# A change to a kernel

A Trainium2 kernel in raw Bass. Each change is traced through the code before it is run; then its result is given, and at the end why.

## The inputs

From the reference program:

~~~python
kernel_name = 'mk_vit_tower_d1_tok_img256_r4_5ad12a'
~~~

The reference program's inputs, by name, type and shape:

~~~text
x: float32 [2, 64, 64, 64]
L0_tok_bases: float32 [64, 3]
L0_tok_W_spline: float32 [64, 192]
L0_tok_b_spline: float32 [64]
L0_tok_W_base: float32 [64, 64]
L0_tok_b_base: float32 [64]
L0_attn_g: float32 []
L0_attn_W_uv: float32 [64, 384]
L0_attn_b_uv: float32 [384]
L0_attn_gamma: float32 [2, 128]
L0_attn_beta: float32 [2, 128]
L0_attn_W_o: float32 [128, 64]
L0_attn_b_o: float32 [64]
L0_ffn_ln1_w: float32 [64]
L0_ffn_ln2_w: float32 [64]
L0_ffn_wq: float32 [64, 64]
L0_ffn_wk: float32 [32, 64]
L0_ffn_wv: float32 [32, 64]
L0_ffn_wo: float32 [64, 64]
L0_ffn_router_w: float32 [8, 64]
L0_ffn_w1: float32 [8, 170, 64]
L0_ffn_w2: float32 [8, 64, 170]
L0_ffn_w3: float32 [8, 170, 64]
~~~

## The kernel

This version passes the check below. Parts that the changes do not touch are left out, as marked.

~~~python
from contextlib import ExitStack
import numpy as np
import concourse.bass as bass
from concourse import mybir
F32 = mybir.dt.float32
F32R = mybir.dt.float32r
BF16 = mybir.dt.bfloat16
ALU = mybir.AluOpType
ACT = mybir.ActivationFunctionType
AX = mybir.AxisListType
P = 128
BATCH, SEQ, C = 2, 4096, 64
TILES = BATCH * SEQ // P
BT = SEQ // P
CH = 512
CT = CH // P
CHUNKS = SEQ // CH
GH = 128
NH, NKV, HD = 4, 2, 16
QKV = (NH + 2 * NKV) * HD
ROPED = (NH + NKV) * HD
Q_PARTS = (0, 0, 1, 0, 2, 1)
K_PARTS = (0, 1, 0, 2, 0, 1)
STACK = len(Q_PARTS) * HD
SHIFT = 3
VW = 32
NE, TOPK, EHID = 8, 2, 170
HIDDEN = NE * EHID
HM = -(-HIDDEN // P)
LN_EPS, RMS_EPS, NORM_EPS = 1e-5, 1e-6, 1e-5
def bcast(ap, axis, n):
    a = ap.unsqueeze(axis)
    shape = list(a.shape)
    shape[axis] = n
    return a.broadcast_to(shape)
class Chain:
    def __init__(self, eng, sem):
        self.eng, self.sem, self.n, self.base = eng, sem, 0, None
    def then(self, ins):
        ins.then_inc(self.sem, 1)
        self.n += 1
    def ready(self):
        self.eng.wait_ge(self.sem, self.n if self.base is None else self.base + self.n)
    def enter(self, base):
        self.outer, self.base, self.n = self.n, base, 0
    def leave(self, per, times):
        assert self.n == per, self.n
        self.base, self.n = None, self.outer + per * times
# ... lines 49 to 51 left out
    def sb(self, name, shape, dt=F32):
        return self.ctx.enter_context(self.nc.sbuf_tensor(f"{self.tag}.{name}", shape, dt))
    def ps(self, name, shape, dt=F32):
        return self.ctx.enter_context(self.nc.psum_tensor(f"{self.tag}.{name}", shape, dt))
    def sem(self, name):
        return self.ctx.enter_context(self.nc.semaphore(f"{self.tag}.{name}"))
def token_embedding(nc, d, H, XC, scale):
# ... lines 59 to 61 left out
    with ExitStack() as ctx:
# ... lines 63 to 96 left out
        def _(act):
# ... lines 98 to 103 left out
            for b in range(BATCH):
                act.wait_ge(x_in[b], 32)
                with act.Fori(0, STEPS // 2) as i:
                    for j in range(2):
                        act.wait_ge(feat_free, 2 * i + (STEPS * b + j + 1))
                        for f in range(2):
                            act.activation(feat[:, j, f, :], x2[:, b, bass.ds(i * (2 * W) + j * W, W)],
# ... lines 111 to 115 left out
        def _(pe):
            pe.sem_inc(feat_free, 2)
            pe.wait_ge(weights_in, 80)
            with pe.Fori(0, BATCH * STEPS // 2) as i:
# ... lines 120 to 131 left out
        def _(pool):
            for b in range(BATCH):
                with pool.Fori(0, STEPS // 2) as i:
                    for j in range(2):
                        pool.wait_ge(sigmoids_made, 4 * i + (2 * STEPS * b + 2 * j + 1))
                        pool.tensor_tensor(feat[0:C, j, 0, :], feat[0:C, j, 0, :],
                                           x2[0:C, b, bass.ds(i * (2 * W) + j * W, W)],
                                           ALU.mult).then_inc(silu_made, 1)
        @block.vector
        def _(dve):
# ... lines 142 to 146 left out
            with dve.Fori(0, BATCH * STEPS // 2) as i:
                for j in range(2):
                    dve.wait_ge(h_ready, 2 * i + (j + 1))
                    dve.tensor_tensor(H[:, bass.ds(i * (2 * WT) + j * WT, WT), :],
                                      pH[:, j, :].rearrange("p (t c) -> p t c", c=C),
                                      bcast(bias[:], 1, WT), ALU.add).then_inc(h_free, 1)
# ... lines 153 to 159 left out
            chain.then(dve.tensor_tensor(norm[:], root[:, 1, :], inv[:], ALU.mult))
# ... lines 161 to 165 left out
            chain.then(dve.scalar_tensor_tensor(out=scale[:], in0=norm[:], scalar=g[:, 0:1], in1=inv[:],
                                                op0=ALU.mult, op1=ALU.mult))
            chain.ready()
def centre(dve, chain, H, XC, square, sums, mean, var):
    chain.then(dve.tensor_reduce(sums[:], H[:], AX.X, ALU.add))
    chain.ready()
    chain.then(dve.tensor_scalar(mean[:], sums[:], 1.0 / C, None, ALU.mult))
    chain.ready()
    chain.then(dve.tensor_tensor(XC[:], H[:], bcast(mean[:], 2, C), ALU.subtract))
    chain.ready()
    chain.then(dve.tensor_tensor(square[:], XC[:], XC[:], ALU.mult))
# ... lines 177 to 179 left out
    chain.then(dve.tensor_scalar(var[:], sums[:], 1.0 / C, None, ALU.mult))
def split_weights(dve, chain, raw, hi, lo):
    chain.then(dve.tensor_copy(hi, raw))
    chain.ready()
    chain.then(dve.tensor_tensor(lo, raw, hi.bitcast(F32), ALU.subtract))
def split_rows(dve, chain, src, pair):
    chain.then(dve.tensor_copy(pair[:, :, 0:C].bitcast(F32R), src))
    chain.ready()
    chain.then(dve.tensor_tensor(pair[:, :, C:2 * C], src, pair[:, :, 0:C], ALU.subtract))
def gated_attention(nc, d, H, XC, scale, ident):
    PAIRS = BT // 2
    AHEAD = 3
    SLOTS = 4
    LASTQ = CHUNKS - 1
    with ExitStack() as ctx:
# ... lines 195 to 201 left out
        warm = m.sb("warm", [P, 1])
# ... lines 203 to 205 left out
        pair = m.sb("pair", [P, CT, 2 * C])
# ... lines 207 to 210 left out
        Vhi = m.sb("Vhi", [P, BT, GH], F32R)
        Vlo = m.sb("Vlo", [P, BT, GH], F32R)
# ... lines 213 to 227 left out
        pair_made = m.sem("pair_made")
        xT_ready = m.sem("xT_ready")
# ... lines 230 to 254 left out
        pool_chain = m.sem("pool_chain")
# ... lines 256 to 266 left out
        def _(pe):
            def gated_wait(sem, value):
                pe.wait_ge(sem, value)
                pe.sem_inc(pe_gate, 1)
            pe.wait_ge(weights_in, 96)
            pe.wait_ge(split_done, 1)
            with pe.Fori(0, BATCH) as b:
                n0 = b * CHUNKS
                def turn(c):
                    gated_wait(pair_made, n0 + c + 1)
                    gated_wait(xT_made, n0 + c + 1)
                    for t in range(CT):
                        last = pe.transpose(pT[:, t * P:(t + 1) * P], pair[:, t, :], ident[:])
                    last.then_inc(xT_ready, 1)
# ... lines 281 to 297 left out
                with pe.Fori(0, LASTQ) as c:
# ... lines 299 to 301 left out
                project_base_u(LASTQ)
                project_v(LASTQ)
# ... lines 304 to 307 left out
                def scores(qb, p):
                    gated_wait(relu_made, (n0 + qb) * PAIRS + (p + 1))
                    qs = slice(qb * CH, (qb + 1) * CH) if isinstance(qb, int) else bass.ds(qb * CH, CH)
                    for j in range(2):
                        kt = slice((2 * p + j) * P, (2 * p + j + 1) * P)
# ... lines 313 to 346 left out
                with pe.Fori(0, LASTQ) as qb:
                    query_block(qb, False)
                query_block(LASTQ, True)
        @block.scalar
        def _(act):
            def gated_wait(sem, value):
                act.wait_ge(sem, value)
                act.sem_inc(act_gate, 1)
# ... lines 355 to 358 left out
            with act.Fori(0, BATCH) as b:
                act.activation(warm[:], cols[:, 0:1], ACT.Silu)
                with act.Fori(0, CHUNKS) as c:
# ... lines 362 to 367 left out
                    act.activation(uT[:, bass.ds(c * CH, CH)], pU, ACT.Silu, bias=bcol[:, 0:1]).then_inc(u_made, 1)
                    gated_wait(q_made, n + 2)
                    act.activation(qhi[:, bass.ds(c * CH, CH)], q, ACT.Copy).then_inc(qhi_made, 1)
# ... lines 371 to 374 left out
                    act.activation(Vhi[:, bass.ds(c * CT, CT), :], vs, ACT.Copy).then_inc(vhi_made, 1)
                with act.Fori(0, CHUNKS * PAIRS // SLOTS) as i:
# ... lines 377 to 386 left out
        def _(pool):
# ... lines 388 to 391 left out
            pool.tensor_tensor(H[:], H[:], bcast(bo[:], 1, TILES), ALU.add).then_inc(bo_added, 1)
            with pool.Fori(0, BATCH) as b:
                with pool.Fori(0, CHUNKS) as c:
                    chain.enter((b * CHUNKS + c) * 2)
                    pool.wait_ge(base_made, b * CHUNKS + c + 1)
                    pool.sem_inc(pool_gate, 1)
                    chain.then(pool.tensor_scalar(k, base, gb[:, 1:2], gb[:, 3:4], ALU.mult, ALU.add))
                    chain.ready()
                    hi = khi[:, bass.ds(c * CH, CH)]
                    chain.then(pool.tensor_copy(hi, k))
                    chain.ready()
                    pool.tensor_tensor(klo[:, bass.ds(c * CH, CH)], k, hi.bitcast(F32),
                                       ALU.subtract).then_inc(k_made, 1)
                    chain.leave(2, 0)
        @block.vector
        def _(dve):
            chain = Chain(dve, dve_chain)
            def gated_wait(sem, value):
                dve.wait_ge(sem, value)
                dve.sem_inc(dve_gate, 1)
            for credit, many in ((vb_made, 1), (q_made, 1), (vlo_made, 1), (xT_made, 1), (lo_made, 4), (gated_made, 1), (h_made, 1)):
                dve.sem_inc(credit, many)
            dve.sem_inc(xT_ready, 1)
# ... lines 415 to 421 left out
            with dve.Fori(0, BATCH) as b:
                n0 = b * CHUNKS
                def split(c):
                    chain.enter((n0 + c) * 2 + SPLITS)
                    tiles = bass.ds(b * BT + c * CT, CT)
                    chain.then(dve.tensor_tensor(xn[:], XC[:, tiles, :], bcast(scale[:, tiles], 2, C), ALU.mult))
                    gated_wait(xT_ready, n0 + c + 1)
                    chain.ready()
                    chain.then(dve.tensor_copy(pair[:, :, 0:C].bitcast(F32R), xn[:]))
                    chain.ready()
                    dve.tensor_tensor(pair[:, :, C:2 * C], xn[:], pair[:, :, 0:C],
                                      ALU.subtract).then_inc(pair_made, 1)
                    chain.leave(2, 0)
                def take_rows(c):
                    gated_wait(xT_ready, n0 + c + 2)
                    gated_wait(v_ready, n0 + c)
                    dve.tensor_copy(xT, pT).then_inc(xT_made, 1)
                def operands(c):
                    gated_wait(base_made, n0 + c + 1)
                    gated_wait(qlo_made, n0 + c + 1)
                    dve.tensor_scalar(q, base, gb[:, 0:1], gb[:, 2:3], ALU.mult, ALU.add).then_inc(q_made, 1)
                    gated_wait(v_ready, n0 + c + 1)
                    gated_wait(vs_made, n0 + c + 1)
                    dve.tensor_tensor(vb, pV.rearrange("p (t c) -> p t c", c=GH), bcast(bv[:], 1, CT),
                                      ALU.add).then_inc(vb_made, 1)
                def remainders(c):
                    gated_wait(qhi_made, n0 + c + 1)
                    own = bass.ds(c * CH, CH) if not isinstance(c, int) else slice(c * CH, (c + 1) * CH)
                    dve.tensor_tensor(qlo[:, own], q, qhi[:, own].bitcast(F32), ALU.subtract).then_inc(qlo_made, 1)
                    gated_wait(vhi_made, n0 + c + 1)
                    own = bass.ds(c * CT, CT) if not isinstance(c, int) else slice(c * CT, (c + 1) * CT)
                    dve.tensor_tensor(Vlo[:, own, :], vs, Vhi[:, own, :].bitcast(F32),
                                      ALU.subtract).then_inc(vlo_made, 1)
                split(0)
                take_rows(0)
                split(1)
                operands(0)
                with dve.Fori(1, LASTQ) as c:
                    take_rows(c)
                    split(c + 1)
                    remainders(c - 1)
                    operands(c)
                take_rows(LASTQ)
                remainders(LASTQ - 1)
                operands(LASTQ)
                remainders(LASTQ)
                def remainder(qb, p):
                    g = (n0 + qb) * PAIRS + p
                    gated_wait(hi_made, g + 1)
                    for j in range(2):
                        half = attn[:, p % 2, j * CH:(j + 1) * CH]
                        dve.tensor_tensor(half, half, half, ALU.mult).then_inc(squared, 1)
                    gated_wait(pairs_summed, g + (1 + SLOTS - 2))
                    for j in range(2):
                        own = slice(j * CH, (j + 1) * CH)
                        gated_wait(squared, 2 * g + (j + 1))
                        dve.tensor_tensor(attn_lo[:, p % 2, own], attn[:, p % 2, own],
                                          attn_hi[:, p % SLOTS, own].bitcast(F32), ALU.subtract).then_inc(lo_made, 1)
                def gate(qb):
                    gated_wait(pairs_summed, (n0 + qb) * PAIRS + (PAIRS + SLOTS))
                    own = bass.ds(qb * CH, CH) if not isinstance(qb, int) else slice(qb * CH, (qb + 1) * CH)
                    dve.scalar_tensor_tensor(out=gated[:], in0=pO[:], scalar=1.0 / GH, in1=uT[:, own],
                                             op0=ALU.mult, op1=ALU.mult).then_inc(gated_made, 1)
                def add_y(qb):
                    gated_wait(y_ready, n0 + qb + 1)
                    tiles = bass.ds(b * BT + qb * CT, CT)
                    dve.tensor_tensor(H[:, tiles, :], pY[:, 0:CT * C].rearrange("p (t c) -> p t c", c=C),
                                      H[:, tiles, :], ALU.add).then_inc(h_made, 1)
# ... lines 490 to 500 left out
                with dve.Fori(0, LASTQ) as qb:
                    query_block(qb, False)
                query_block(LASTQ, True)
def normed_input(nc, H, XC, X2, inv_rms):
    with ExitStack() as ctx:
# ... lines 506 to 524 left out
        def _(dve):
            chain = Chain(dve, dve_chain)
            centre(dve, chain, H, XC, square, sums, mean, var)
            chain.ready()
            dve.tensor_scalar(shifted[:], var[:], LN_EPS, None, ALU.add).then_inc(shifted_made, 1)
            dve.wait_ge(root_made, 1)
            chain.then(dve.reciprocal(inv[:], root[:]))
            chain.ready()
            chain.then(dve.tensor_tensor(X2[:], XC[:], bcast(inv[:], 2, C), ALU.mult))
            chain.then(dve.tensor_tensor(ms[:], var[:], inv[:], ALU.mult))
            chain.ready()
            chain.then(dve.tensor_tensor(ms[:], ms[:], inv[:], ALU.mult))
            chain.ready()
            dve.tensor_scalar(shifted[:], ms[:], RMS_EPS, None, ALU.add).then_inc(shifted_made, 1)
            dve.wait_ge(root_made, 2)
            chain.then(dve.reciprocal(inv_rms[:], root[:]))
# ... lines 541 to 546 stand in the diff
    with ExitStack() as ctx:
        m = Scope(nc, ctx, "ca")
        wraw = m.sb("wraw", [P, QKV])
        whi = m.sb("whi", [P, QKV], F32R)
        wlo = m.sb("wlo", [P, QKV], F32R)
        woraw = m.sb("woraw", [P, C])
# ... lines 553 to 558 stand in the diff
        pair = m.sb("pair", [P, CT, 2 * C])
        xT = m.sb("xT", [P, CH], F32R)
        direct = m.sb("direct", [P, CT, NH + NKV, HD])
        turned = m.sb("turned", [P, CT, NH + NKV, HD])
        QK = m.sb("QK", [P, BT, ROPED])
        KS = m.sb("KS", [P, CT, NKV, STACK], BF16)
        QS = m.sb("QS", [P, 2, CT, NH, STACK], BF16)
        rest = m.sb("rest", [P, CT, NH, HD])
        KT = m.sb("KT", [STACK + SHIFT, NKV, SEQ], BF16)
        QT = m.sb("QT", [STACK + SHIFT, 3, NH, CH], BF16)
        VA = m.sb("VA", [P, BT, NKV, VW])
        VS = m.sb("VS", [P, CT, NKV, VW])
        zeros = m.sb("zeros", [P, CH], BF16)
        probs = m.sb("probs", [P, 2, NH, CH])
        peaks = m.sb("peaks", [P, CT, NH, CHUNKS])
        peak = m.sb("peak", [P, CT, NH])
        left = m.sb("left", [P, CT, NH])
        shift = m.sb("shift", [P, CT, NH, SHIFT + 1], BF16)
        oT = m.sb("oT", [P, CH])
        inv = m.sb("inv", [P, CT, NH])
        y = m.sb("y", [P, CT, C])
        ypair = m.sb("ypair", [P, CT, 2 * C])
        yT = m.sb("yT", [P, CH], F32R)
        pS = m.ps("pS", [P, 2, 512])
        pM = m.ps("pM", [P, 4, 512])
        pO = m.ps("pO", [P, 512])
        pX = m.ps("pX", [P, 512])
        pK, pT, pQ = pM[:, 0, :].bitcast(BF16), pM[:, 2, :], pM[:, 3, :]
# ... lines 587 to 598 stand in the diff
        qs_made = m.sem("qs_made")
        qT_ready = m.sem("qT_ready")
        qT_made = m.sem("qT_made")
        raw_ready = m.sem("raw_ready")
        raw_free = m.sem("raw_free")
        shift_made = m.sem("shift_made")
        shiftT_ready = m.sem("shiftT_ready")
        shiftT_made = m.sem("shiftT_made")
        vs_made = m.sem("vs_made")
        scores_ready = m.sem("scores_ready")
        probs_made = m.sem("probs_made")
        weighed = m.sem("weighed")
        o_copied = m.sem("o_copied")
        oT_ready = m.sem("oT_ready")
# ... lines 613 to 618 left out
        pool_chain = m.sem("pool_chain")
# ... lines 620 to 630 left out
        def _(pe):
            def gated_wait(sem, value):
                pe.wait_ge(sem, value)
                pe.sem_inc(pe_gate, 1)
            pe.sem_inc(qT_ready, 4)
            pe.sem_inc(weighed, CT)
            pe.sem_inc(xT_ready, 1)
# ... lines 638 to 641 left out
            with pe.Fori(0, BATCH) as b:
                s0 = b * FULL
                def turn_rows(n):
                    gated_wait(pair_made, n + 1)
                    gated_wait(xT_made, n + 1)
                    for t in range(CT):
                        last = pe.transpose(pT[:, t * P:(t + 1) * P], pair[:, t, :], ident[:])
                    last.then_inc(xT_ready, 1)
# ... lines 650 to 657 left out
                def turn_keys(n):
                    gated_wait(ks_made, n + 1)
                    gated_wait(kT_made, n + 1)
                    for kv in range(NKV):
                        for t in range(CT):
                            col = (kv * CT + t) * P
                            last = pe.transpose(pK[0:STACK, col:col + P], KS[:, t, kv, :], identb[:])
                    last.then_inc(kT_ready, 1)
# ... lines 666 to 668 left out
                with pe.Fori(1, CHUNKS) as c:
# ... lines 670 to 672 left out
                turn_keys(n0 + LASTQ)
                gated_wait(kT_made, (b + 1) * CHUNKS + 1)
                gated_wait(v_made, (b + 1) * CHUNKS + 1)
                def turn_queries(qb, half):
                    n = b * CHUNKS + qb
                    gated_wait(qs_made, n + 1)
                    gated_wait(qT_made, 2 * n + half + 1)
                    bank = pX[:].bitcast(BF16)
                    for h in range(2):
                        for t in range(CT):
                            col = (h * CT + t) * P
                            last = pe.transpose(bank[0:STACK, col:col + P], QS[:, qb % 2, t, 2 * half + h, :],
                                                identb[:])
                    last.then_inc(qT_ready, 1)
                def turn_shift(qb, half):
# ... lines 688 to 691 left out
                    for h in range(2):
                        for t in range(CT):
                            col = (h * CT + t) * P
                            last = pe.transpose(bank[STACK:STACK + SHIFT, col:col + P],
                                                shift[:, t, 2 * half + h, 0:SHIFT], identb[:])
                    last.then_inc(shiftT_ready, 1)
                def raw_scores(qb, order, c, t, diag=False):
                    unit = s0 + before(qb) + order
                    keys = (t + 1) * P if diag else CH
                    for k in range(2):
                        pe.wait_ge(raw_free, 2 * unit + (k + 1))
                        for h in (2 * k, 2 * k + 1):
                            rhs = KT[0:STACK, h // 2, c * CH:c * CH + keys] if isinstance(c, int) else \
                                KT[0:STACK, h // 2, bass.ds(c * CH, CH)]
                            last = pe.matmul(pM[:, h, 0:keys], QT[0:STACK, qb % 3, h, t * P:(t + 1) * P], rhs,
# ... lines 707 to 711 left out
                def scores(qb, order, c, t, heads, diag=False):
                    step = s0 + before(qb) + order
                    q0 = t * P if diag else 0
                    for h in heads:
                        gated_wait(probs_made, 4 * step + (h - 1 if qb == LASTQ else h + 1))
                        out = pM[:, h, :] if qb == LASTQ else pS[:, h % 2, :]
                        lhsT = KT[:, h // 2, (4 * c + t) * P:(4 * c + t + 1) * P] if isinstance(c, int) else \
                            KT[:, h // 2, bass.ds(c * CH + t * P, P)]
# ... lines 720 to 723 left out
                def weigh(qb, order, slot, q0=0):
                    step = s0 + before(qb) + order
                    pe.wait_ge(probs_made, 4 * step + 6)
                    for h in range(NH):
# ... lines 728 to 755 left out
                def step(qb, order, c, t, between=None, diag=False):
                    q0 = t * P if diag else 0
                    before_q0 = (t - 1) * P if diag and t else 0
                    now, later = ((0, 1, 2, 3), ()) if qb == LASTQ else ((0, 1), (2, 3))
# ... lines 760 to 784 left out
                for qb in range(CHUNKS):
                    n = n0 + qb
                    if qb == LASTQ:
                        gated_wait(raw_free, 2 * (s0 + FULL) + 2)
                    gated_wait(o_copied, n + 1)
                    pe.matmul(pO[:], zeros[:, 0:P], zeros[:], start=True, stop=False, skip_group_check=True)
                    def key_chunk(c, opens=False):
                        for t in range(CT):
                            order = 4 * c + t
                            def more_maxima():
                                if qb < LASTQ:
# ... lines 796 to 807 left out
                    if qb > 1:
                        with pe.Fori(1, qb) as c:
# ... lines 810 to 813 left out
                    for t in range(CT):
                        step(qb, CT * qb + t, qb, t, (lambda: None) if qb == 0 and t == 0 else None, diag=True)
                        take_maxima(side, 1)
                        if t < 2 and qb < LASTQ:
# ... lines 818 to 820 left out
                        if t == 2:
                            take_maxima(side, 1)
                            if qb < LASTQ:
# ... lines 824 to 837 left out
                        turn_queries(qb + 3, 0)
                    take_maxima(side, 1)
                gated_wait(x3_made, (b + 1) * CHUNKS)
                turn_output(LASTQ)
                turn_y(LASTQ)
                project_y(LASTQ)
                gated_wait(x3_made, (b + 1) * CHUNKS + 1)
        @block.scalar
        def _(act):
            def gated_wait(sem, value):
                act.wait_ge(sem, value)
                act.sem_inc(act_gate, 1)
            for credit, many in ((v_made, 1), (kT_made, 1), (qT_made, 1), (shiftT_made, 1), (probs_made, 2),
# ... lines 851 to 868 stand in the diff
                                   pX[rows, :].bitcast(BF16), ACT.Copy).then_inc(made, 1)
                def take_queries(qb, half):
                    take(qT_ready, 2 * (b * CHUNKS + qb) + half + 5, qT_made, slice(0, STACK), qb, half)
                def take_shift(qb, half):
                    take(shiftT_ready, 2 * (b * CHUNKS + qb) + half + 1, shiftT_made,
                         slice(STACK, STACK + SHIFT), qb, half)
                def exps(qb, order, slot, q0=0):
                    step = s0 + before(qb) + order
                    gated_wait(weighed, step + (CT - 1))
                    for h in range(NH):
                        act.wait_ge(scores_ready, 4 * step + (h + 1))
                        if h == NH - 1:
                            gated_wait(vs_made, step + 1)
                        src = pM[:, h, :] if qb == LASTQ else pS[:, h % 2, :]
                        act.activation(probs[:, slot % 2, h, q0:CH], src[:, q0:CH], ACT.Exp,
                                       scale=float(HD) ** -0.5).then_inc(probs_made, 1)
# ... lines 885 to 887 left out
                for qb in range(CHUNKS):
                    if qb:
                        with act.Fori(0, qb) as c:
                            for t in range(CT):
                                exps(qb, 4 * c + t, t)
                    for t in range(CT):
                        exps(qb, CT * qb + t, t, t * P)
                        if t < 2 and qb < LASTQ:
# ... lines 896 to 898 left out
                    act.activation(oT[:], pO[:], ACT.Copy).then_inc(o_copied, 1)
# ... lines 900 to 902 left out
        def _(pool):
            chain = Chain(pool, pool_chain)
            def gated_wait(sem, value):
                pool.wait_ge(sem, value)
                pool.sem_inc(pool_gate, 1)
            def chained():
                chain.ready()
                if chain.base is not None:
                    pool.sem_inc(pool_gate, 1)
            def stack(src, out, res, parts, signal):
                def block_of(i):
                    return out[:, :, :, i * HD:(i + 1) * HD]
                first = [parts.index(k) for k in range(3)]
                chain.then(pool.tensor_copy(block_of(first[0]), src))
                chained()
                chain.then(pool.tensor_tensor(res, src, block_of(first[0]), ALU.subtract))
                chained()
                chain.then(pool.tensor_copy(block_of(first[1]), res))
                chained()
                chain.then(pool.tensor_tensor(res, res, block_of(first[1]), ALU.subtract))
                chained()
                chain.then(pool.tensor_copy(block_of(first[2]), res))
                for i, k in enumerate(parts):
                    if i not in first:
                        chain.then(pool.tensor_copy(block_of(i), block_of(first[k])))
                chained()
                pool.sem_inc(signal, 1)
            pool.memset(VA[:], 0.0).then_inc(fills_done, 1)
            pool.wait_ge(fills_done, 1)
            pool.memset(KT[STACK:STACK + SHIFT, :, :], 1.0).then_inc(fills_done, 1)
# ... lines 933 to 952 stand in the diff
                    chain.leave(PER, 0)
                def stage_values(qb, order, c, t, slot):
                    gated_wait(weighed, s0 + before(qb) + order + 1)
                    if isinstance(c, int):
                        pool.tensor_copy(VS[:, slot, :, :], VA[:, 4 * c + t, :, :]).then_inc(vs_made, 1)
# ... lines 958 to 965 stand in the diff
                            for t in range(CT):
                                stage_values(qb, 4 * c + t, c, t, t)
                        if qb + 3 < CHUNKS:
                            stack_queries(qb + 3)
                    for t in range(CT):
                        stage_values(qb, CT * qb + t, qb, t, t)
                    if qb == 0:
                        stack_queries(3)
        @block.vector
        def _(dve):
# ... lines 976 to 982 stand in the diff
            split_weights(dve, chain, wraw[:], whi[:], wlo[:])
            split_weights(dve, chain, woraw[:], wohi[:], wolo[:])
# ... lines 985 to 991 stand in the diff
                dve.sem_inc(dve_gate, 1)
            def chained():
                chain.ready()
                dve.sem_inc(dve_gate, 1)
# ... lines 996 to 1010 stand in the diff
                    dve.tensor_copy(xT[:], pT).then_inc(xT_made, 1)
                def rope(c):
                    own = bass.ds(c * CT, CT) if not isinstance(c, int) else slice(c * CT, (c + 1) * CT)
                    gated_wait(qkv_ready, b * CHUNKS + c + 2)
                    qk = pQ.rearrange("p (t n) -> p t n", n=QKV)[:, :, 0:ROPED].rearrange(
                        "p t (h e) -> p t h e", e=HD)
                    chain.then(dve.tensor_tensor(direct[:], qk, bcast(cos[:, own, :], 2, NH + NKV), ALU.mult))
                    half = HD // 2
                    for lo, hi in ((0, half), (half, 0)):
                        chain.then(dve.tensor_tensor(turned[:, :, :, lo:lo + half], qk[:, :, :, hi:hi + half],
                                                     bcast(sin[:, own, lo:lo + half], 2, NH + NKV), ALU.mult))
                    chained()
                    chain.then(dve.tensor_tensor(QK[:, own, :].rearrange("p t (h e) -> p t h e", e=HD),
# ... lines 1024 to 1042 stand in the diff
                    at = slice(c, c + 1) if isinstance(c, int) else bass.ds(c, 1)
                    for k in range(2):
                        gated_wait(raw_ready, 2 * unit + (k + 1))
                        dve.tensor_reduce(peaks[:, t, 2 * k:2 * k + 2, at].rearrange("p h c -> p (h c)"),
                                          pM[:, 2 * k:2 * k + 2, 0:keys], AX.X, ALU.max).then_inc(raw_free, 1)
                def make_shift(qb):
                    gated_wait(raw_free, 2 * (s0 + before(qb + 1)) + 2)
                    chain.then(dve.tensor_reduce(peak[:], peaks[:, :, :, 0:qb + 1], AX.X, ALU.max, negate=True))
                    chained()
                    chain.then(dve.tensor_copy(shift[:, :, :, 0], peak[:]))
                    chained()
                    chain.then(dve.tensor_tensor(left[:], peak[:], shift[:, :, :, 0], ALU.subtract))
                    chained()
                    chain.then(dve.tensor_copy(shift[:, :, :, 1], left[:]))
                    chained()
                    chain.then(dve.tensor_tensor(left[:], left[:], shift[:, :, :, 1], ALU.subtract))
                    chained()
                    chain.then(dve.tensor_copy(shift[:, :, :, 2], left[:]))
                    chained()
                    dve.sem_inc(shift_made, 1)
                def normalise(qb):
                    gated_wait(oT_ready, b * CHUNKS + qb + 2)
                    o = pX[:].rearrange("p (t h e) -> p t h e", h=NH, e=VW)
                    chain.then(dve.reciprocal(inv[:], o[:, :, :, HD]))
                    chained()
                    chain.then(dve.tensor_tensor(y[:].rearrange("p t (h e) -> p t h e", e=HD), o[:, :, :, 0:HD],
                                                 bcast(inv[:], 3, HD), ALU.mult))
                    chained()
                    chain.then(dve.tensor_copy(ypair[:, :, 0:C].bitcast(F32R), y[:]))
                    chained()
                    chain.then(dve.tensor_tensor(ypair[:, :, C:2 * C], y[:], ypair[:, :, 0:C], ALU.subtract))
                    chained()
# ... lines 1075 to 1078 left out
                def add_y(qb):
                    gated_wait(wo_ready, b * CHUNKS + qb + 1)
                    tiles = bass.ds(b * BT + qb * CT, CT)
                    chain.then(dve.tensor_tensor(X2[:, tiles, :], pX[:, 0:CT * C].rearrange("p (t c) -> p t c", c=C),
                                                 X2[:, tiles, :], ALU.add))
                    chained()
                    dve.sem_inc(x3_made, 1)
                chain.enter(c0 + CHUNKS * PREP)
# ... lines 1087 to 1097 left out
                for qb in range(CHUNKS):
                    if qb and qb < LASTQ:
                        with dve.Fori(0, qb) as c:
                            for t in range(CT):
                                maxima(qb + 1, 4 * c + (2 * CT + t), c, t)
                    if qb < LASTQ:
# ... lines 1104 to 1115 left out
                normalise(LASTQ)
                take_y(LASTQ)
                add_y(LASTQ)
                chain.leave(CHUNKS * TAIL, 0)
def routing(nc, d, X3, ident, fT, weight, expert_weights):
    w1hi, w1lo, w3hi, w3lo, w2 = expert_weights
    with ExitStack() as ctx:
# ... lines 1123 to 1134 left out
        pair = m.sb("pair", [P, CT, 2 * C])
# ... lines 1136 to 1150 left out
        pair_made = m.sem("pair_made")
        xT_ready = m.sem("xT_ready")
# ... lines 1153 to 1155 left out
        pool_chain = m.sem("pool_chain")
# ... lines 1157 to 1175 left out
        def _(act):
# ... lines 1177 to 1179 left out
            with act.Fori(0, N) as n:
                act.wait_ge(xT_made, n + 2)
                act.sem_inc(act_gate, 1)
                act.activation(fT[:, bass.ds(n * CH, CH)], xT[:].bitcast(F32), ACT.Copy).then_inc(fT_made, 1)
            act.wait_ge(margin_made, 1)
            act.activation(prob[:], prob[:], ACT.Exp).then_inc(exp_made, 1)
        @block.tensor
        def _(pe):
            def gated_wait(sem, value):
                pe.wait_ge(sem, value)
                pe.sem_inc(pe_gate, 1)
            pe.wait_ge(split_done, 1)
            def turn(n):
                gated_wait(pair_made, n + 1)
                gated_wait(xT_made, n + 1)
                for t in range(CT):
                    last = pe.transpose(pT[:, t * P:(t + 1) * P], pair[:, t, :], ident[:])
                last.then_inc(xT_ready, 1)
# ... lines 1198 to 1206 left out
            with pe.Fori(0, N - 1) as n:
# ... lines 1208 to 1211 left out
        def _(pool):
            chain = Chain(pool, pool_chain)
            pool.wait_ge(expert_weights_in, 80)
            for raw, hi, lo in ((raw1, w1hi, w1lo), (raw3, w3hi, w3lo)):
                chain.then(pool.tensor_scalar(raw[:], raw[:], ln2[:, 0:1], None, ALU.mult))
# ... lines 1217 to 1220 left out
        def _(dve):
            chain = Chain(dve, dve_chain)
            def gated_wait(sem, value):
                dve.wait_ge(sem, value)
                dve.sem_inc(dve_gate, 1)
            for credit in (logits_made, logits_ready, xT_made, xT_ready):
                dve.sem_inc(credit, 1)
            dve.wait_ge(weights_in, 80)
            chain.then(dve.tensor_scalar(rraw[:], rraw[:], ln2[:, 0:1], None, ALU.mult))
# ... lines 1230 to 1233 left out
            chain.then(dve.tensor_tensor(square[:], X3[:], X3[:], ALU.mult))
# ... lines 1235 to 1237 left out
            dve.tensor_scalar(ms[:], ms[:], 1.0 / C, RMS_EPS, ALU.mult, ALU.add).then_inc(ms_made, 1)
# ... lines 1239 to 1242 left out
            def split(n):
                chain.enter(n * 2 + before)
                tiles = bass.ds(n * CT, CT)
                chain.then(dve.tensor_tensor(flat[:], X3[:, tiles, :], bcast(inv[:, tiles], 2, C), ALU.mult))
                gated_wait(xT_ready, n + 1)
                chain.ready()
                chain.then(dve.tensor_copy(pair[:, :, 0:C].bitcast(F32R), flat[:]))
                chain.ready()
                dve.tensor_tensor(pair[:, :, C:2 * C], flat[:], pair[:, :, 0:C], ALU.subtract).then_inc(pair_made, 1)
                chain.leave(2, 0)
            def take_rows(n):
                gated_wait(xT_ready, n + 2)
                gated_wait(logits_ready, n + 1)
                gated_wait(fT_made, n + 1)
                dve.tensor_copy(xT[:], pT[:]).then_inc(xT_made, 1)
            def take_logits(n):
                gated_wait(logits_ready, n + 2)
                tiles = bass.ds(n * CT, CT) if not isinstance(n, int) else slice(n * CT, (n + 1) * CT)
                dve.tensor_copy(logits[:, tiles, :], pL[:, 0:CT * NE].rearrange("p (t e) -> p t e", e=NE)) \
                    .then_inc(logits_made, 1)
            split(0)
            with dve.Fori(0, N - 1) as n:
                take_rows(n)
                split(n + 1)
                take_logits(n)
            take_rows(N - 1)
# ... lines 1269 to 1273 left out
            dve.tensor_tensor(prob[:], logits[:], bcast(top[:], 2, NE), ALU.subtract).then_inc(margin_made, 1)
# ... lines 1275 to 1279 left out
            chain.then(dve.tensor_tensor(prob[:], prob[:], bcast(total[:], 2, NE), ALU.mult))
            chain.ready()
            chain.then(dve.tensor_tensor(above[:], bcast(prob[:], 2, NE), bcast(prob[:], 3, NE), ALU.is_gt))
            chain.then(dve.tensor_tensor(level[:], bcast(prob[:], 2, NE), bcast(prob[:], 3, NE), ALU.is_ge))
            chain.ready()
            chain.then(dve.tensor_tensor(level[:].rearrange("p t a b -> p t (a b)"),
                                         level[:].rearrange("p t a b -> p t (a b)"),
                                         bcast(earlier[:].rearrange("p a b -> p (a b)"), 1, TILES), ALU.mult))
# ... lines 1288 to 1294 left out
            chain.then(dve.tensor_tensor(prob[:], prob[:], rank[:], ALU.mult))
# ... lines 1296 to 1302 left out
            chain.then(dve.tensor_tensor(weight[:], prob[:], bcast(total[:], 2, NE), ALU.mult))
# ... lines 1304 to 1310 left out
class At:
# ... lines 1312 to 1317 left out
    def span(self, per, start=0, size=None):
        size = per if size is None else size
        first = self.of(per) + start
        return slice(first, first + size) if self.i is None else bass.ds(first, size)
def experts(nc, d, H, X3, fT, weight, weights, out):
# ... lines 1323 to 1326 left out
    with ExitStack() as ctx:
# ... lines 1328 to 1353 left out
        def _(sp):
            rows = out.rearrange("b (t p) c -> p (b t) c", p=P)
            with sp.Fori(0, N) as n:
                sp.wait_ge(out_made, n + 1)
                sp.sem_inc(sp_gate, 1)
                sp.dma_start(rows[:, bass.ds(n * CT, CT), :], H[:, bass.ds(n * CT, CT), :]).then_inc(stored, 16)
# ... lines 1360 to 1364 left out
        def _(pe):
            def gated_wait(sem, value):
                pe.wait_ge(sem, value)
                pe.sem_inc(pe_gate, 1)
            def project(n, k):
                rows = blocks[k][0]
                cols = slice(k * P, k * P + rows)
# ... lines 1372 to 1405 left out
            with pe.Fori(0, N // 2 - 1) as i:
# ... lines 1407 to 1411 left out
        def _(act):
            def gated_wait(sem, value):
                act.wait_ge(sem, value)
                act.sem_inc(act_gate, 1)
# ... lines 1416 to 1422 left out
            def take_y(n, t):
                gated_wait(y_ready, n.of(CT) + (t + 1))
                gated_wait(y_scaled, n.of(CT) + (t + 1))
                act.activation(by_expert[:, t, :], pY[:, t, :], ACT.Copy).then_inc(y_copied, 1)
# ... lines 1427 to 1437 left out
            with act.Fori(0, N // 2 - 1) as i:
# ... lines 1439 to 1444 left out
        def _(dve):
            def gated_wait(sem, value):
                dve.wait_ge(sem, value)
                dve.sem_inc(dve_gate, 1)
# ... lines 1449 to 1452 left out
            def multiply(n, k):
# ... lines 1454 to 1460 left out
                dve.tensor_tensor(hidden[0:rows, k, :], pB[0:rows, (k + n.odd) % 2, :], act1[0:rows, (k + n.odd) % 2, :],
                                  ALU.mult).then_inc(hidden_made, 1)
            def scale(n, t):
                gated_wait(y_copied, n.of(CT) + (t + 1 + CT))
                gated_wait(mixed_made, n.of(CT) + (t + 1))
                dve.tensor_tensor(scaled[:, t % 2, :, :], by_expert[:, t, :].rearrange("p (e c) -> p e c", c=C),
                                  bcast(weight[:, n.span(CT, t, 1), :].rearrange("p a e -> p (a e)"), 2, C),
                                  ALU.mult).then_inc(y_scaled, 1)
# ... lines 1469 to 1472 left out
            def finish(n):
                gated_wait(mixed_made, n.of(CT) + (CT + 2))
                tiles = n.span(CT)
                dve.tensor_tensor(H[:, tiles, :], H[:, tiles, :], mixed[:], ALU.add).then_inc(out_made, 1)
# ... lines 1477 to 1489 left out
            with dve.Fori(0, N // 2 - 1) as i:
# ... lines 1491 to 1500 left out
def program(nc, d, out):
    with ExitStack() as ctx:
# ... lines 1503 to 1525 left out
        with ExitStack() as late:
# ... lines 1527 to 1529 left out
            split = [r.sb(name, [P, HIDDEN], F32R) for name in ("w1hi", "w1lo", "w3hi", "w3lo")]
            w2 = r.sb("w2", [P, sum(e1 - e0 for _, e0, e1 in hidden_blocks()) * C])
            weights = (*split, w2)
            routing(nc, d, XC, ident, fT, weight, weights)
            experts(nc, d, H, XC, fT, weight, weights, out)
def down_blocks(w2):
    rows = np.ascontiguousarray(w2.transpose(0, 2, 1)).reshape(HIDDEN, C)
    parts = []
    for k, (n, e0, e1) in enumerate(hidden_blocks()):
        for e in range(e0, e1):
            block = np.zeros((P, C), np.float32)
            a, b = max(k * P, e * EHID), min(k * P + n, (e + 1) * EHID)
            block[a - k * P:b - k * P] = rows[a:b]
            parts.append(block)
    return np.ascontiguousarray(np.concatenate(parts, axis=1))
def shape_constants():
    freq = 1.0 / 10000.0 ** (np.arange(0, HD, 2, dtype=np.float32) / HD)
# ... lines 1547 to 1549 left out
    sin[:, :HD // 2] *= -1
    row, col = np.arange(P)[:, None], np.arange(P)[None, :]
    masks = np.stack([np.where(row > col, np.float32(-1e30), np.float32(0)),
                      np.where(col > row, np.float32(-1e30), np.float32(0))], axis=1)
    tiled = [np.ascontiguousarray(t.reshape(BT, P, HD).transpose(1, 0, 2)) for t in (cos, sin)]
    earlier = np.tril(np.ones((NE, NE), np.float32), -1)
    return {"earlier": np.ascontiguousarray(np.broadcast_to(earlier, (P, NE, NE))), "cos": tiled[0], "sin": tiled[1], "masks": np.ascontiguousarray(masks.astype(np.float32))}
def kernel(x, L0_tok_bases, L0_tok_W_spline, L0_tok_b_spline, L0_tok_W_base, L0_tok_b_base, L0_attn_g,
# ... lines 1558 to 1566 left out
    arrays = {
        "x": asc(np.asarray(x).reshape(BATCH, C, SEQ)),
        "wtok": asc(np.stack([np.concatenate([wb.T, ws[:, :, 0].T]),
# ... lines 1570 to 1593 left out
~~~

## The check

Each version is built for the chip and then run in the instruction-level simulator with its race detector on. The run must end, and the outputs must be finite and agree with the reference within bounds. A version can fail by a data race, a semaphore race, a deadlock, NaN or inf, wrong values, a read of memory that it has not written, or a refusal by the build. The simulator fills memory that was never written with NaN and refuses most reads of bytes that still belong to an earlier tile.

## Change 1, to the kernel above

~~~diff
--- before.py
+++ after.py
@@ -541,6 +541,7 @@
             chain.ready()
 def causal_attention(nc, d, X2, inv_rms, ident, identb, masks):
     LASTQ = CHUNKS - 1
+    STACKED = CHUNKS + 2
     FULL = CHUNKS * (CHUNKS + 1) // 2 * CT
     def before(qb):
         return 2 * qb * (qb + 1)
@@ -553,6 +554,7 @@
         wohi = m.sb("wohi", [P, C], F32R)
         wolo = m.sb("wolo", [P, C], F32R)
         ln1 = m.sb("ln1", [P, 1])
+        warm = m.sb("warm", [P, 1])
         cos = m.sb("cos", [P, BT, HD])
         sin = m.sb("sin", [P, BT, HD])
         hx = m.sb("hx", [P, CT, C])
@@ -587,12 +589,15 @@
         weights_in = m.sem("weights_in")
         split_done = m.sem("split_done")
         fills_done = m.sem("fills_done")
+        zeros_made = m.sem("zeros_made")
         pair_made = m.sem("pair_made")
         xT_ready = m.sem("xT_ready")
         xT_made = m.sem("xT_made")
         qkv_ready = m.sem("qkv_ready")
         roped = m.sem("roped")
         v_made = m.sem("v_made")
+        parts_made = m.sem("parts_made")
+        rests_made = m.sem("rests_made")
         ks_made = m.sem("ks_made")
         kT_ready = m.sem("kT_ready")
         kT_made = m.sem("kT_made")
@@ -851,18 +856,46 @@
                                  (o_copied, 1)):
                 act.sem_inc(credit, many)
             act.wait_ge(fills_done, 3)
+            act.wait_ge(zeros_made, 1)
             with act.Fori(0, BATCH) as b:
                 s0 = b * FULL
-                with act.Fori(0, CHUNKS) as c:
-                    n = b * CHUNKS + c
-                    gated_wait(roped, n + 1)
-                    act.activation(VA[:, bass.ds(c * CT, CT), :, 0:HD],
+                act.activation(warm[:], zeros[:, 0:1], ACT.Exp)
+                def take_values(c):
+                    gated_wait(roped, b * CHUNKS + c + 1)
+                    own = bass.ds(c * CT, CT) if not isinstance(c, int) else slice(c * CT, (c + 1) * CT)
+                    act.activation(VA[:, own, :, 0:HD],
                                    pQ.rearrange("p (t n) -> p t n", n=QKV)[:, :, ROPED:QKV]
                                    .rearrange("p t (k e) -> p t k e", e=HD), ACT.Copy).then_inc(v_made, 1)
-                    gated_wait(kT_ready, n + 2)
-                    act.activation(KT[0:STACK, :, bass.ds(c * CH, CH)],
+                def take_keys(c):
+                    gated_wait(kT_ready, b * CHUNKS + c + 1)
+                    own = bass.ds(c * CH, CH) if not isinstance(c, int) else slice(c * CH, (c + 1) * CH)
+                    act.activation(KT[0:STACK, :, own],
                                    pK[0:STACK, :].rearrange("p (k n) -> p k n", n=CH),
                                    ACT.Copy).then_inc(kT_made, 1)
+                def stack_parts(s, src, out, res, parts, signal):
+                    for k in range(3):
+                        if k:
+                            gated_wait(rests_made, 2 * STACKED * b + (2 * s + k))
+                        for i in (i for i in range(len(parts)) if parts[i] == k):
+                            last = act.activation(out[:, :, :, i * HD:(i + 1) * HD], res if k else src, ACT.Copy)
+                        last.then_inc(signal if k == 2 else parts_made, 1)
+                def stack_keys(c):
+                    own = bass.ds(c * CT, CT) if not isinstance(c, int) else slice(c * CT, (c + 1) * CT)
+                    stack_parts(c, QK[:, own, NH * HD:ROPED].rearrange("p t (h e) -> p t h e", e=HD), KS[:],
+                                rest[:, :, 0:NKV, :], K_PARTS, ks_made)
+                def stack_queries(qb):
+                    gated_wait(qT_ready, 2 * (b * CHUNKS + qb) + 2)
+                    stack_parts(CHUNKS + qb, QK[:, qb * CT:(qb + 1) * CT, 0:NH * HD].rearrange(
+                        "p t (h e) -> p t h e", e=HD), QS[:, qb % 2, :, :, :], rest[:], Q_PARTS, qs_made)
+                take_values(0)
+                stack_keys(0)
+                with act.Fori(1, CHUNKS) as c:
+                    take_values(c)
+                    take_keys(c - 1)
+                    stack_keys(c)
+                stack_queries(0)
+                take_keys(LASTQ)
+                stack_queries(1)
                 def take(ready, value, made, rows, qb, half):
                     gated_wait(ready, value)
                     act.activation(QT[rows, qb % 3, 2 * half:2 * half + 2, :].rearrange("p h n -> p (h n)"),
@@ -933,20 +966,43 @@
             pool.wait_ge(fills_done, 2)
             pool.memset(VA[:, :, :, HD:HD + 1], 1.0).then_inc(fills_done, 1)
             pool.sem_inc(oT_ready, 1)
-            pool.sem_inc(kT_ready, 1)
             PER = 8
+            IMAGE = 2 * CHUNKS + (CHUNKS - 2) * PER
             with pool.Fori(0, BATCH) as b:
                 s0 = b * FULL
-                with pool.Fori(0, CHUNKS) as c:
-                    chain.enter(b * (2 * CHUNKS * PER) + c * PER)
-                    n = b * CHUNKS + c
-                    gated_wait(roped, n + 1)
-                    gated_wait(kT_ready, n + 1)
-                    stack(QK[:, bass.ds(c * CT, CT), NH * HD:ROPED].rearrange("p t (h e) -> p t h e", e=HD),
-                          KS[:], rest[:, :, 0:NKV, :], K_PARTS, ks_made)
-                    chain.leave(PER, 0)
+                def split(c):
+                    chain.enter(b * IMAGE + c * 2)
+                    tiles = bass.ds(b * BT + c * CT, CT)
+                    chain.then(pool.tensor_tensor(hx[:], X2[:, tiles, :], bcast(inv_rms[:, tiles], 2, C), ALU.mult))
+                    chained()
+                    gated_wait(xT_ready, b * CHUNKS + c + 1)
+                    chain.then(pool.tensor_copy(pair[:, :, 0:C].bitcast(F32R), hx[:]))
+                    chained()
+                    pool.tensor_tensor(pair[:, :, C:2 * C], hx[:], pair[:, :, 0:C],
+                                       ALU.subtract).then_inc(pair_made, 1)
+                    chain.leave(2, 0)
+                def rests(s, src, out, res, parts):
+                    for k in range(2):
+                        gated_wait(parts_made, 2 * STACKED * b + (2 * s + k + 1))
+                        if k:
+                            gated_wait(rests_made, 2 * STACKED * b + (2 * s + 1))
+                        i = parts.index(k)
+                        pool.tensor_tensor(res, res if k else src, out[:, :, :, i * HD:(i + 1) * HD],
+                                           ALU.subtract).then_inc(rests_made, 1)
+                def key_rests(c):
+                    own = bass.ds(c * CT, CT) if not isinstance(c, int) else slice(c * CT, (c + 1) * CT)
+                    rests(c, QK[:, own, NH * HD:ROPED].rearrange("p t (h e) -> p t h e", e=HD), KS[:],
+                          rest[:, :, 0:NKV, :], K_PARTS)
+                split(0)
+                with pool.Fori(0, LASTQ) as c:
+                    split(c + 1)
+                    key_rests(c)
+                key_rests(LASTQ)
+                for qb in range(2):
+                    rests(CHUNKS + qb, QK[:, qb * CT:(qb + 1) * CT, 0:NH * HD].rearrange("p t (h e) -> p t h e", e=HD),
+                          QS[:, qb % 2, :, :, :], rest[:], Q_PARTS)
                 def stack_queries(qb):
-                    chain.enter(b * (2 * CHUNKS * PER) + (CHUNKS + qb) * PER)
+                    chain.enter(b * IMAGE + (2 * CHUNKS + (qb - 2) * PER))
                     gated_wait(qT_ready, 2 * (b * CHUNKS + qb) + 2)
                     stack(QK[:, qb * CT:(qb + 1) * CT, 0:NH * HD].rearrange("p t (h e) -> p t h e", e=HD),
                           QS[:, qb % 2, :, :, :], rest[:], Q_PARTS, qs_made)
@@ -958,8 +1014,7 @@
                     else:
                         pool.tensor_copy(VS[:, slot:slot + 1, :, :],
                                          VA[:, bass.ds(c * CT + t, 1), :, :]).then_inc(vs_made, 1)
-                for qb in range(3):
-                    stack_queries(qb)
+                stack_queries(2)
                 for qb in range(CHUNKS):
                     if qb:
                         with pool.Fori(0, qb) as c:
@@ -976,7 +1031,7 @@
             chain = Chain(dve, dve_chain)
             for credit, many in ((raw_free, 2), (x3_made, 1), (xT_made, 1)):
                 dve.sem_inc(credit, many)
-            dve.memset(zeros[:], 0.0)
+            dve.memset(zeros[:], 0.0).then_inc(zeros_made, 1)
             dve.wait_ge(weights_in, 128)
             chain.then(dve.tensor_scalar(wraw[:], wraw[:], ln1[:, 0:1], None, ALU.mult))
             chain.ready()
@@ -985,7 +1040,7 @@
             chain.ready()
             dve.sem_inc(split_done, 1)
             SPLITS = chain.n
-            PREP = 6
+            PREP = 4
             TAIL = 11
             def gated_wait(sem, value):
                 dve.wait_ge(sem, value)
@@ -996,15 +1051,6 @@
             with dve.Fori(0, BATCH) as b:
                 s0 = b * FULL
                 c0 = b * (CHUNKS * (PREP + TAIL)) + SPLITS
-                def split(c):
-                    tiles = bass.ds(b * BT + c * CT, CT)
-                    chain.then(dve.tensor_tensor(hx[:], X2[:, tiles, :], bcast(inv_rms[:, tiles], 2, C), ALU.mult))
-                    chained()
-                    gated_wait(xT_ready, b * CHUNKS + c + 1)
-                    chain.then(dve.tensor_copy(pair[:, :, 0:C].bitcast(F32R), hx[:]))
-                    chained()
-                    dve.tensor_tensor(pair[:, :, C:2 * C], hx[:], pair[:, :, 0:C],
-                                      ALU.subtract).then_inc(pair_made, 1)
                 def take_rows(c):
                     gated_wait(xT_ready, b * CHUNKS + c + 2)
                     gated_wait(qkv_ready, b * CHUNKS + c + 1)
@@ -1024,19 +1070,15 @@
                                                  direct[:], turned[:], ALU.add))
                     chained()
                     dve.sem_inc(roped, 1)
-                chain.enter(c0)
-                split(0)
-                chain.leave(2, 0)
+                take_rows(0)
                 with dve.Fori(0, LASTQ) as c:
-                    chain.enter(c0 + 2 + c * PREP)
-                    take_rows(c)
-                    split(c + 1)
+                    chain.enter(c0 + c * PREP)
                     rope(c)
+                    take_rows(c + 1)
                     chain.leave(PREP, 0)
-                chain.enter(c0 + 2 + LASTQ * PREP)
-                take_rows(LASTQ)
+                chain.enter(c0 + LASTQ * PREP)
                 rope(LASTQ)
-                chain.leave(4, 0)
+                chain.leave(PREP, 0)
                 def maxima(qb, order, c, t, diag=False):
                     unit = s0 + before(qb) + order
                     keys = (t + 1) * P if diag else CH
~~~

### Trace

1. Hunks in order.
 - `STACKED = CHUNKS + 2` is 10.
 - New SBUF `warm` [P,1].
 - New semaphores `zeros_made`, `parts_made`, `rests_made`.
 - ACT: waits for `zeros_made`, a warming Exp, `take_values`, `take_keys`, and `stack_parts` for the keys and queries 0 and 1. It touches VA, KT, KS, QS, `rest`, QK, pQ and pK.
 - Pool: loses the `kT_ready` credit. It gains `split` (hx, pair) and `rests` (rest), and rebases its chain with `IMAGE`. `stack_queries` remains for 2 to 7.
 - DVE: `zeros` memset signals, PREP goes 6 to 4, `split` is removed, and `take_rows(c + 1)` follows `rope(c)`.

2. Legality. ACT Copy from fp32 QK to bf16 KS or QS has three free dimensions in SBUF. Pool `split` and `rests` use SBUF only, so the Pool ban on PSUM is kept. `pool.tensor_copy(... F32R)` has a precedent in `khi`. `warm` adds 4 data bytes per partition. Its input `zeros[:, 0:1]` is written by the DVE memset, whose `zeros_made` ACT awaits.

3. Chain counts. DVE `rope` makes direct, two turned and QK, which is 4 = PREP. Per image that is 8*4 + 8*11 = 120 = `CHUNKS * (PREP + TAIL)`. Pool `split` makes 2, so 16 for eight. `stack` makes 3 + 2 + 3 = 8, so six calls give 48. 16 + 48 = 64 = IMAGE, and `stack_queries(2)` enters at 16. All agree.

4. `parts_made` and `rests_made`. For s = 0, ACT copies the k = 0 blocks and raises parts to 1. Pool waits for 1, subtracts, and raises rests to 1. ACT waits for 1, copies the k = 1 blocks, and raises parts to 2. Pool waits for parts 2 and rests 1, subtracts, and raises rests to 2. ACT waits for 2, copies the k = 2 block and raises `ks_made`. A middle trip s = 4 uses 9, 10 on each. The last, s = 9, uses 19, 20. Image 1 starts from 20 = `2 * STACKED * b`. Pool reads the first block of a part while only the last copy signals. ACT is strict FIFO by the Trainium skill's TensorE page, and passing code relies on a later chain signal for the unsignalled `zeros` memset.

5. `kT_ready` without its credit. ACT now waits for `b * CHUNKS + c + 1`: `take_keys(0)` waits for 1, made by `turn_keys(0)`, and `take_keys(7)` for 8. The old wait was n + 2 with one credit. KS for c = 1 is written after `take_keys(0)`, so PE has finished reading KS. The last trip follows the same order.

6. Could the preparation deadlock? PE `turn_rows(1)` needs `pair_made` 2 and `xT_made` 2. Pool runs `split(1)` before `key_rests(0)`, needing only `xT_ready` 2 from `turn_rows(0)` plus the credit. DVE gives `take_rows(0)`, then `rope(0)` after `qkv_ready` 2. ACT needs `roped` 1. For c = 4, Pool reaches `split(4)` after `key_rests(2)`, which needs ACT and `roped` 3 only. Lines 666 to 668 and 670 to 672 are left out, so the exact PE order is not seen. The printed waits show no cycle.

7. `rest` shared by two engines. Can Pool's `stack_queries(2)` overwrite `rest` while ACT still copies part 2 of query 1? Pool waits for `qT_ready` 6, which is 4 credits plus both halves of query 0. Half 1 on PE waits for `qT_made` 2, and one is a credit, so ACT must have completed a `take` of queries. Those are issued after `stack_queries(1)`. The copy is ordered before the overwrite. In image 1 the values are 22 and 18, with the same result. Between keys, `parts_made` of the next stack comes after the earlier ACT read.

8. `qs_made` now has two incrementers, ACT for 0 and 1, Pool for 2 to 7. Step 7's path orders Pool's third increment after ACT's second. In image 1, ACT's increment for n = 8 follows ACT's take of query 7, which PE transposed only after `qs_made` 8. The order is total.

9. QK and X2 across images. `rope` in image 1 depends on PE, which waited for `x3_made` at the end of image 0 and had turned every query. Pool's early `split(0)` of image 1 reads tiles 32 to 35, while `add_y` of image 0 writes below 32. `pair` reuse is closed by `gated_wait(xT_ready, b * CHUNKS + c + 1)`.

10. hx, the block removed from DVE. In the old order `split(0)` was followed by `take_rows(0)`, whose `xT_ready` 2 wait implied `pair_made` 1, so the last reader of hx had finished before `split(1)` wrote it. On Pool the sequence is now `split(0)` then, at c = 0, `split(c + 1)`.
 - The last instruction of `split(0)` is `pool.tensor_tensor(pair[:, :, C:2 * C], hx[:], ...).then_inc(pair_made, 1)`, a read of hx that is not in the chain.
 - The next Pool engine instruction is `chain.then(pool.tensor_tensor(hx[:], X2[:, tiles, :], ...))`, a write of the same hx.
 - `chain.enter(b * IMAGE + 2)` emits no wait, and `gated_wait(xT_ready, 2)` stands after the write.
 Nothing but queue position separates that read and that write.

11. Does queue position suffice? The GPSIMD page of the Trainium skill says completion does not hold back the next Pool instruction. It also says each core works through its own partitions in turn, so silicon probably survives this. It does not say how a race check treats it. The surrounding code waits for exactly such cases: DVE `operands` waits for its own `qlo_made` before rewriting q, beyond the ACT reader already awaited in `remainders`. Pool waits on its own `fills_done` between fills. No printed place of the passing code overwrites an operand straight behind its same-engine reader with no wait.

12. Later trips. At c = 1, `split(2)` follows `key_rests(0)`, which waits for `parts_made` 1. ACT got there through `roped` 1, `qkv_ready` 2, the projection, `xT_made`, the transposes and `pair_made` 1. That orders only the hx reader of chunk 0. The reader of chunk 1 is in `split(1)`, and `split(2)` needs `pair_made` 2. `key_rests(0)` awaits nothing from `turn_rows(1)` in the printed lines. Step 6's reliance on it is unaffected, but the gap recurs at c = 1 and onward unless the left-out PE order closes it.

13. Weighing. Counters, credits, `rest`, KS, QS and the two-writer `qs_made` hold. The exposed place is hx, rewritten by `split(c + 1)` with no wait on `pair_made` or on a chain that includes its reader. It occurs on every schedule at c = 0. A checker that wants same-engine overwrites ordered by a semaphore would report a data race there. One that takes queue order for write-after-read would let the kernel pass with right values. The forecast leans to the race.

Verdict before the run: it fails with a data race (chance of passing: 46 in 100).

### Result

The version failed with a data race.

~~~text
RaceCondition: Single-core race (core 0)
WRITE(ca.hx) without proper synchronization with prior op READ(ca.hx) which is Pool instruction #85, but this WRITE is only synchronized with Pool instructions through #84.
Prior Instruction I-10100 :  PL TensorTensor out=[dt.float32@ca.pair_set+64:[[512, 128], [128, 4], [1, 64]]] in=[dt.float32@ca.hx_set:[[256, 128], [1, 256]], dt.float32@ca.pair_set:[[512, 128], [128, 4], [1, 64]]] op=AluOpType.subtract  update:S[ca.pair_made]++1
Current Instruction I-10106 :  PL TensorTensor out=[dt.float32@ca.hx_set:[[256, 128], [1, 256]]] in=[dt.float32@all.XC_set:R[Pool_tmp_10117][[4096, 128], [1, 256]], dt.float32@all.scale_set:R[Pool_tmp_10121][[64, 128], [1, 4], [0, 64]]] op=AluOpType.mult  update:S[ca.pool_chain]++1
~~~

## Trying a fix

Step 10 found it: Pool instruction #85 is the unchained `hx` read that raises `ca.pair_made`; the write of `ca.hx` is synchronized only through #84, the last chained copy. A repair must make `split(c)` await all `b * CHUNKS + c` earlier `pair_made` counts before writing, covering every trip.

~~~diff
--- before.py
+++ after.py
@@ -973,4 +973,5 @@
                 def split(c):
                     chain.enter(b * IMAGE + c * 2)
+                    gated_wait(pair_made, b * CHUNKS + c)
                     tiles = bass.ds(b * BT + c * CT, CT)
                     chain.then(pool.tensor_tensor(hx[:], X2[:, tiles, :], bcast(inv_rms[:, tiles], 2, C), ALU.mult))
~~~

`pair_made` has no printed credit, and each Pool split raises it once, so the wait counts exactly the earlier splits and includes the `hx` reader. The first value is 0; image 1 starts at 8. Later increments follow the wait on Pool, so neither a semaphore race nor a cycle arises, and chain counts stay at 2. The remaining risk is a second race around the ACT and Pool hand-over of parts, hidden until now, or in left-out PE lines. Chance of passing: 83 in 100.

The patched version passed the check.

The run confirms that the wait on `pair_made` removes the reported race and that the check finds no other fault behind it; the patched version was not run on a chip. The patch cures the fault and keeps the whole change, giving up only the overlap of a split's first multiply with the previous split's last subtract. "A repair must make `split(c)` await all" is too strong: chaining that last reader, with the counts adjusted and a wait behind it, would order the pair too. Nor need a repair cover every trip: in the printed code only the write in `split(1)` of each image lacked a path, as the hindsight shows for step 12.

## Why change 1 failed

The rule comes from the message: a Pool write behind a Pool read of the same bytes needs a semaphore path or an explicit drain, and queue order does not count. Before the change, the wait for `xT_ready` in `take_rows` stood between two splits on DVE and supplied that path.

Only the checker objects. Both instructions cover all 128 partitions from start 0, so one core reads and rewrites the same partitions. By the GPSIMD page of the Trainium skill, a core starts the next instruction once its share of the last is done.

The trace in hindsight. The forecast before the first run leaned the right way. Step 10 decided it; step 11 left open whether queue order suffices, and the message settles that it does not for the checker.

Step 6 is false in "needs ACT and `roped` 3 only": before `stack_keys(2)` ACT issues `take_keys(1)`, which waits for `kT_ready` 2 from the PE's `turn_keys(1)`. The conclusion of no cycle still holds for the patched version, which completed.

Step 6 rests on the left-out PE order. Step 12 is false in that the gap recurs at c = 1 unless the PE order closes it. Between `split(1)` and `split(2)`, Pool runs `key_rests(0)`, whose second pass waits for `rests_made` 1. A Pool subtract queued behind chunk 1's `hx` reader raises that count. The message's "through #84" shows that the checker takes a wait on one Pool instruction to cover the earlier ones. Every later trip has the same wait, so the open place is c = 0 in each image. The counts in steps 3, 4, 5, 7 and 8 recount correctly.

To carry over. When a block moves to another engine and loses the call that stood between its repetitions, check that each scratch buffer's last reader is reached by a semaphore wait or an explicit drain before the next trip's first write, even on the same queue.
